# A change to a kernel

A Trainium2 kernel in raw Bass. Each change is traced through the code before it is run; then its result is given, and at the end why.

## The inputs

From the reference program:

~~~python
kernel_name = 'mk_gnn_preln_d2_gnn_r8_dd2f54'
~~~

The reference program's inputs, by name, type and shape:

~~~text
x: float32 [12500, 128]
src: int32 [212500]
dst: int32 [212500]
L0_gnn_w_s: float32 [128, 128]
L0_gnn_w_n: float32 [128, 128]
L1_gnn_W_msg: float32 [128, 128]
L1_gnn_b_msg: float32 [128]
L1_gnn_W_att: float32 [256, 1]
L1_gnn_b_att: float32 [1]
L1_gnn_W_ih: float32 [384, 128]
L1_gnn_b_ih: float32 [384]
L1_gnn_W_hh: float32 [384, 128]
L1_gnn_b_hh: float32 [384]
L1_gnn_gamma: float32 [128]
L1_gnn_beta: float32 [128]
~~~

## The kernel

This version passes the check below. Parts that the changes do not touch are left out, as marked.

~~~python
from contextlib import ExitStack
import concourse.bass as bass
from concourse import mybir
P = 128
D = 128
TPB = 17
STRIDE = 8
MARGIN = 64
ROW1 = 144
LN_EPS = 1e-5
BN_EPS = 1e-5
OFF = float(1 << 20)
GROUPS = ((0, 4), (4, 8), (8, 12), (12, TPB))
STEP_EDGES = TPB * P
ALU = mybir.AluOpType
ACT = mybir.ActivationFunctionType
AX = mybir.AxisListType
F32 = mybir.dt.float32
I32 = mybir.dt.int32
def pairs(eng, count, body, last_apart=False):
    turns = count // 2
    end = turns - 1 if last_apart and turns > 1 else turns
    body(0, 0, True)
    body(1, 1, True)
    if end > 1:
        with eng.Fori(1, end, 1) as turn:
            body(turn * 2, 0, False)
            body(turn * 2 + 1, 1, False)
    if end < turns:
        body(count - 2, 0, False)
        body(count - 1, 1, False)
def gnn_program(nc, x, src, dst, w_s, w_n, w_msg, b_msg, w_att, b_att, w_ih, b_ih, w_hh, b_hh,
                gamma, beta, out):
    N = x.shape[0]
    E = src.shape[0]
    NB = -(-N // P)
    assert NB % 2 == 0 and -(-E // STEP_EDGES) == NB and STRIDE * TPB >= P
    TAIL = N - (NB - 1) * P
    EFULL = E // STEP_EDGES
    ETAIL = E - EFULL * STEP_EDGES
    COLS = MARGIN + NB * P + MARGIN
    LB = 7 if NB % 14 == 0 else NB // 2
    NCH = NB // LB
    TILES = NB * TPB
    TURNS = -(-TPB // 4)
    WIN = STRIDE * (TPB - 1) + P
    PAD0 = EFULL // 32 * 32
    SLOTS = [(j0 + (j0 > 0), j1 + 1) for j0, j1 in GROUPS]
    EDGE_DMAS = ((PAD0 > 0) + EFULL - PAD0 + (ETAIL > 0))
    msg_table = nc.dram_tensor("msg_table", [NB * P, ROW1], F32, kind="Internal").ap()
    x1_rows = nc.dram_tensor("x1_rows", [NB * P, D], F32, kind="Internal").ap()
    h1t_blocks = nc.dram_tensor("h1t_blocks", [NB, D, P], F32, kind="Internal").ap()
    ctx = ExitStack()
    with ctx:
        def sb(name, shape, dt=F32):
            return ctx.enter_context(nc.sbuf_tensor(name, shape, dt))
        def sem(name):
            return ctx.enter_context(nc.semaphore(name))
        agg = sb("agg", [P, COLS])
        adx = sb("adx", [P, COLS])
# ... lines 61 to 63 left out
        rows = sb("rows", [P, 2, TPB, ROW1])
# ... lines 65 to 82 left out
        eps = sb("eps", [P, 1])
# ... lines 84 to 95 left out
        row_stats = sb("row_stats", [P, TPB + 1, 6])
        row_mv = sb("row_mv", [P, TPB + 1, 2])
        row_std = sb("row_std", [P, TPB + 1])
        row_rstd = sb("row_rstd", [P, TPB + 1])
        row_shift = sb("row_shift", [P, TPB + 1])
        h0b = sb("h0b", [P, 2, D])
        h0T = sb("h0T", [D, 2, P])
        aggs = sb("aggs", [D, 2, P])
        x1b = sb("x1b", [P, 2, D])
# ... lines 105 to 112 left out
        STAGED = 4 * STEP_EDGES
# ... lines 114 to 121 left out
        ps = ctx.enter_context(nc.psum_tensor("ps", [P, 8, 512], F32))
        ps_agg = ps[:, 0:2, 0:WIN]
        ps_t = ps[:, 2, :]
# ... lines 125 to 132 left out
        def block_cols(k, w=P):
            return bass.ds(k * P + MARGIN, w)
# ... lines 135 to 138 left out
        gathered = [sem(f"gathered{s}") for s in range(2 * TPB)]
# ... lines 140 to 161 left out
        rstd_ready = [sem(f"rstd_ready{g}") for g in range(len(GROUPS))]
        shift_ready = [sem(f"shift_ready{g}") for g in range(len(GROUPS))]
        rows_normed = [sem(f"rows_normed{g}") for g in range(len(GROUPS))]
        own_waits = sem("own_waits")
        gen_idx = sem("gen_idx")
        gen_ln_dve = sem("gen_ln_dve")
        gen_std = sem("gen_std")
# ... lines 169 to 175 left out
        sel_ready = sem("sel_ready")
        sums_ready = [sem(f"sums_ready{n}") for n in range(2)]
# ... lines 178 to 180 left out
        n0_turned = sem("n0_turned")
        n0_h0T = sem("n0_h0T")
# ... lines 183 to 194 left out
        n0_ad = sem("n0_ad")
# ... lines 196 to 206 left out
        y_scaled = sem("y_scaled")
        y_turned = sem("y_turned")
        y_added = sem("y_added")
        block = ctx.enter_context(nc.Block())
        @block.sync
        def _(sp):
            for to, of, landed in ((e_src_i, src, src_in), (e_dst_i, dst, dst_in)):
                if PAD0:
                    sp.dma_start(to[0:PAD0, :], of[0:PAD0 * STEP_EDGES].rearrange(
                        "(p n) -> p n", n=STEP_EDGES)).then_inc(landed, 16)
                sp.wait_ge(pads_set, 1)
                for q in range(PAD0, EFULL + (ETAIL > 0)):
                    n = STEP_EDGES if q < EFULL else ETAIL
# ... lines 220 to 231 left out
            for to, of in ((weight_s[:], w_s), (weight_n[:], w_n), (weight_m[:, 0:D], w_msg),
# ... lines 233 to 239 left out
                           (b_cols[:, 6:7], gamma.rearrange("(p a) -> p a", a=1)),
                           (b_cols[:, 7:8], beta.rearrange("(p a) -> p a", a=1))):
                sp.dma_start(to, of, allow_slow_non_contiguous=True).then_inc(weights_in, 16)
            def nodes0(k, par, first):
                sp.wait_ge(n0_x1, k + 1)
                sp.dma_start(x1_rows[bass.ds(k * P, P), :], x1b[:, par]).then_inc(x1_out[par], 16)
                sp.wait_ge(n0_h1T, k + 1)
                sp.dma_start(h1t_blocks[bass.ds(k, 1)].rearrange("a f n -> f (a n)"),
                             h1T[:, par]).then_inc(h1t_out[par], 16)
                sp.wait_ge(n0_msg, k + 1)
                sp.dma_start(msg_table[bass.ds(k * P, P), :], msgb[:, par]).then_inc(msg_out[par], 16)
            pairs(sp, NB, nodes0)
            for c in range(2):
                sp.wait_ge(x1_out[c], 16 * (NB // 2))
                sp.wait_ge(h1t_out[c], 16 * (NB // 2))
            def load_h1(k, par):
                sp.dma_start(h1T[:, par], h1t_blocks[bass.ds(k, 1)].rearrange("a f n -> f (a n)")
                             ).then_inc(h1t_in[par], 16)
            load_h1(0, 0)
            load_h1(1, 1)
            def nodes1(k, par, first):
                last = isinstance(k, int) and k >= NB - 2
                if not last:
                    sp.wait_ge(n1_diff, k + 1)
                    load_h1(k + 2, par)
                sp.wait_ge(att_ready[-1], NB if last else k + 2)
                sp.dma_start(adx[:, block_cols(k)], x1_rows[bass.ds(k * P, P), :]).then_inc(x1_in[par], 16)
            pairs(sp, NB, nodes1, last_apart=True)
            def store_y(c, par, first):
                sp.wait_ge(y_added, c + 1)
                last = isinstance(c, int) and c == NCH - 1
                full = LB - 1 if last else LB
                if full:
                    sp.dma_start(out[bass.ds(c * (LB * P), full * P), :].rearrange("(b p) f -> p b f", p=P),
                                 out_s[:, par, 0:full, :]).then_inc(y_out[par], 16)
                if last:
                    sp.dma_start(out[(NB - 1) * P:N, :], out_s[0:TAIL, par, LB - 1, :]
                                 ).then_inc(y_out[par], 16)
            pairs(sp, NCH, store_y, last_apart=True)
            sp.wait_ge(y_out[0], 16 * (NCH // 2))
            sp.wait_ge(y_out[1], 16 * (NCH // 2 + (1 if LB > 1 else 0)))
        TABLES = ((x, D), (msg_table, ROW1))
        @block.gpsimd
        def _(pool):
            nc.gpsimd.memset(ident[:], 0.0).then_inc(zero_set, 1)
            pool.wait_ge(zero_set, 1)
            nc.gpsimd.affine_select(out=ident[:], in_=ident[:], compare_op=ALU.not_equal, fill=1.0, base=0,
                                    pattern=[[-1, P]], channel_multiplier=1).then_inc(consts, 1)
            nc.gpsimd.iota(rowbase_i[:], pattern=[[0, 1]], base=0, channel_multiplier=P).then_inc(consts, 1)
            nc.gpsimd.iota(jbase_i[:], pattern=[[STRIDE, TPB]], base=0, channel_multiplier=0).then_inc(consts, 1)
            nc.gpsimd.iota(select[:, 0].bitcast(I32), pattern=[[STRIDE, TPB], [1, P]], base=-MARGIN,
                           channel_multiplier=0).then_inc(consts, 1)
            nc.gpsimd.iota(blkbase_i[:], pattern=[[P, NB]], base=1 << 20, channel_multiplier=0
                           ).then_inc(consts, 1)
            def gathers(layer, i, par):
                pool.wait_ge(idx_ready, i + (layer * NB + 1)).then_inc(own_waits, 1)
                table, width = TABLES[layer]
                for j in range(TPB):
                    pool.indirect_dma_start(
                        out=rows[:, par, j, 0:width], out_offset=None, in_=table,
                        in_offset=bass.IndirectOffsetOnAxis(ap=idx[:, par, j:j + 1], axis=0)
                    ).then_inc(gathered[par * TPB + j], 16)
            def general(layer):
                table, width = TABLES[layer]
                with pool.If(bad):
                    with pool.Fori(0, TILES, 1) as t:
                        pool.wait_ge(gen_idx, t + (layer * TILES + 1)).then_inc(own_waits, 1)
                        pool.indirect_dma_start(
                            out=gen_row[:, 0:width], out_offset=None, in_=table,
                            in_offset=bass.IndirectOffsetOnAxis(ap=gen_src[:, 0:1], axis=0)
                        ).then_inc(gen_gathered, 16)
                    pool.nop()
            gathers(0, 0, 0)
            gathers(0, 1, 1)
            pool.wait_ge(flag_ready, 1)
            bad = pool.value_load(bad_i[0:1, 0:1], min_val=0, max_val=1)
            general(0)
            with pool.Fori(1, NB // 2, 1) as turn:
                gathers(0, turn * 2, 0)
                gathers(0, turn * 2 + 1, 1)
            for c in range(2):
                pool.wait_ge(msg_out[c], 16 * (NB // 2))
            general(1)
            with pool.Fori(0, NB // 2, 1) as turn:
                gathers(1, turn * 2, 0)
                gathers(1, turn * 2 + 1, 1)
        @block.scalar
        def _(act):
            act.wait_ge(flag_ready, 1)
            bad = act.value_load(bad_i[0:1, 0:1], min_val=0, max_val=1)
            act.wait_ge(weights_ready, 1)
            with act.If(bad):
                with act.Fori(0, TILES, 1) as n:
# ... lines 333 to 336 left out
                    nc.scalar.activation(gen_row[:, 0:D], gen_row[:, 0:D], ACT.Relu, bias=gen_ln[:, 10:11],
                                         scale=gen_ln[:, 9:10]).then_inc(gen_normed, 1)
                act.nop()
            def root(i, g):
                a, b = SLOTS[g]
                act.wait_ge(var_ready[g], i + 1)
                nc.scalar.activation(row_std[:, a:b], row_mv[:, a:b, 1], ACT.Sqrt, bias=eps[:, 0:1]
                                     ).then_inc(std_ready[g], 1)
            def norm(i, par, g):
                act.wait_ge(shift_ready[g], i + 1)
                if g == 0:
                    nc.scalar.activation(h0b[:, par], adx[:, block_cols(i)], ACT.Relu,
                                         bias=row_shift[:, 0:1], scale=row_rstd[:, 0:1])
                for j in range(*GROUPS[g]):
                    last = nc.scalar.activation(rows[:, par, j, 0:D], rows[:, par, j, 0:D], ACT.Relu,
                                                bias=row_shift[:, j + 1:j + 2],
                                                scale=row_rstd[:, j + 1:j + 2])
                last.then_inc(rows_normed[g], 1)
            def keep_sums(k, par):
                act.wait_ge(sums_added[0], NB if isinstance(k, int) and k == NB - 1 else k + 2)
                nc.scalar.copy(aggs[:, par], agg[:, block_cols(k)]).then_inc(n0_agg, 1)
            def std0(k, par):
                act.wait_ge(n0_var, k + 1)
                nc.scalar.activation(nst[:, par, 8:9], nst[:, par, 7:8], ACT.Sqrt, bias=eps[:, 0:1]
                                     ).then_inc(n0_std, 1)
            def keep_h1(k, par):
                act.wait_ge(n0_hT, k + 1)
                if not (isinstance(k, int) and k < 2):
                    act.wait_ge(h1t_out[par], (k - par) * 8)
                nc.scalar.activation(h1T[:, par], ps_h, ACT.Relu).then_inc(n0_h1T, 1)
            def keep_ad(k, par):
                act.wait_ge(n0_proj, k + 1)
                nc.scalar.activation(adx[:, block_cols(k)], ps_a, ACT.Identity,
                                     bias=b_all[:, D:D + 1]).then_inc(n0_ad, 1)
            def step0(i, par, first):
                if not first:
                    keep_sums(i - 2, par)
                root(i, 0)
                root(i, 1)
                norm(i, par, 0)
                if not first:
                    std0(i - 2, par)
                root(i, 2)
                norm(i, par, 1)
                if not first:
                    keep_h1(i - 2, par)
                    keep_ad(i - 2, par)
                root(i, 3)
                norm(i, par, 2)
                norm(i, par, 3)
                act.wait_ge(n0_turned, i + 1)
                nc.scalar.copy(h0T[:, par], ps_t[:, 0:P]).then_inc(n0_h0T, 1)
            pairs(act, NB, step0)
            for stage in (keep_sums, std0, keep_h1, keep_ad):
                stage(NB - 2, 0)
                stage(NB - 1, 1)
            act.wait_ge(n0_ad, NB)
            with act.If(bad):
                with act.Fori(0, TILES, 1) as t:
                    act.wait_ge(gen_gathered, t * 16 + 16 * (TILES + 1))
                    with act.Fori(0, NB, 1) as k:
                        act.wait_ge(gen_add, t * NB + (k + TILES * NB))
                        nc.scalar.activation(gate[:, 0], adx[:, block_cols(k)], ACT.Sigmoid,
                                             bias=gen_row[:, D:D + 1]).then_inc(gen_sig, 1)
                act.wait_ge(gen_add, 2 * TILES * NB)
                act.nop()
            def gates1(k, par):
                act.wait_ge(n1_gates, k + 1)
                nc.scalar.activation(rz[:, par, 0], ps_g1[par][:, 0:P], ACT.Sigmoid, bias=b_rz[:, 0:1])
                nc.scalar.activation(rz[:, par, 1], ps_g1[par][:, P:2 * P], ACT.Sigmoid, bias=b_rz[:, 1:2]
                                     ).then_inc(n1_rz, 1)
            def cand1(k, par):
                act.wait_ge(n1_pre, k + 1)
                nc.scalar.activation(tmp[:, par, 2], tmp[:, par, 1], ACT.Tanh, bias=b_cols[:, 2:3]
                                     ).then_inc(n1_cand, 1)
# ... lines 412 to 432 left out
            def scale(c, par, first):
                if not first:
                    act.wait_ge(y_turned, c - 1)
                nc.scalar.activation(y_s[:, par], agg[:, bass.ds(c * (LB * P) + MARGIN, LB * P)].rearrange(
                    "p (b n) -> p b n", n=P), ACT.Identity, bias=bn[:, 5:6], scale=bn[:, 4:5]
                ).then_inc(y_scaled, 1)
            pairs(act, NCH, scale)
        @block.vector
        def _(dve):
# ... lines 442 to 461 left out
            def turned_tiles():
                for q in range(0, TPB, 4):
                    n = turned[0]
                    turned[0] += 1
                    dve.wait_ge(edges_turned, n + 1)
                    yield q, min(4, TPB - q), ps[:, n % 2, :].rearrange("p (j s) -> p j s", s=P)
# ... lines 468 to 514 left out
            def general(layer):
                base = layer * TILES
                with dve.If(bad):
                    with dve.Fori(0, NB, 1) as i:
                        for j in range(TPB):
                            n = i * TPB + (j + base)
                            v.tensor_copy(gen_src[:, 0:1], srcT[:, bass.ds(i, 1), j])
                            v.tensor_tensor(gen_dst[:, 0:1], dstT[:, bass.ds(i, 1), j],
                                            blkbase[:, bass.ds(i, 1)], ALU.add).then_inc(gen_idx, 1)
                            dve.wait_ge(gen_idx, n + 1).then_inc(own_waits, 1)
                            if layer == 0:
                                dve.wait_ge(gen_gathered, n * 16 + 16).then_inc(own_waits, 1)
                                v.bn_stats(gen_ln[:, 0:6], gen_row[:, 0:D]).then_inc(gen_ln_dve, 1)
                                dve.wait_ge(gen_ln_dve, n * 4 + 1).then_inc(own_waits, 1)
                                v.bn_aggr(gen_ln[:, 6:8], gen_ln[:, 0:6]).then_inc(gen_ln_dve, 1)
                                dve.wait_ge(gen_std, n + 1)
                                v.reciprocal(gen_ln[:, 9:10], gen_ln[:, 8:9]).then_inc(gen_ln_dve, 1)
                                dve.wait_ge(gen_ln_dve, n * 4 + 3)
                                v.scalar_tensor_tensor(out=gen_ln[:, 10:11], in0=gen_ln[:, 6:7], scalar=-1.0,
                                                       in1=gen_ln[:, 9:10], op0=ALU.mult, op1=ALU.mult
                                                       ).then_inc(gen_ln_dve, 1)
                            with dve.Fori(0, NB, 1) as k:
                                u = n * NB + (k + 1)
                                if layer == 0:
                                    v.tensor_scalar(select[:, 0, 0], win[:, MARGIN // STRIDE], gen_dst[:, 0:1],
                                                    None, ALU.is_equal).then_inc(gen_sel, 1)
                                else:
                                    dve.wait_ge(gen_sig, u - TILES * NB)
                                    v.scalar_tensor_tensor(
                                        out=select[:, 0, 0], in0=win[:, MARGIN // STRIDE],
                                        scalar=gen_dst[:, 0:1], in1=gate[:, 0], op0=ALU.is_equal,
                                        op1=ALU.mult).then_inc(gen_sel, 1)
                                dve.wait_ge(gen_sel, u)
                                v.tensor_scalar(gen_dst[:, 0:1], gen_dst[:, 0:1], float(P), None,
                                                ALU.subtract).then_inc(gen_next, 1)
                                dve.wait_ge(gen_mm, u)
                                v.tensor_tensor(agg[:, block_cols(k)], agg[:, block_cols(k)], ps_g, ALU.add
                                                ).then_inc(gen_add, 1)
                                dve.wait_ge(gen_next, u)
                                dve.wait_ge(gen_add, u)
                    dve.nop()
            def add_sums(layer, i, par, first):
                dve.wait_ge(sums_ready[layer], i + 1)
                if not (isinstance(i, int) and i == 0):
                    dve.wait_ge(sums_added[layer], i)
                to = agg[:, bass.ds(i * P, WIN)]
                v.tensor_tensor(to, to, ps_agg[:, par], ALU.add).then_inc(sums_added[layer], 1)
            def next_indices(i, par):
                v.tensor_copy(idx[:, par, :], srcT[:, bass.ds(i + 2, 1), :].rearrange("p s j -> p (s j)")
                              ).then_inc(idx_ready, 1)
            def stats(i, par, g):
                a, b = SLOTS[g]
                if g == 0:
                    v.bn_stats(row_stats[:, 0, :], adx[:, block_cols(i)])
                for j in range(*GROUPS[g]):
                    dve.wait_ge(gathered[par * TPB + j], (i - par) * 8 + 16)
                    last = v.bn_stats(row_stats[:, j + 1, :], rows[:, par, j, 0:D])
                last.then_inc(stats_done[g], 1)
                dve.wait_ge(stats_done[g], i + 1).then_inc(own_waits, 1)
                for slot in range(a, b):
                    last = v.bn_aggr(row_mv[:, slot, :], row_stats[:, slot, :])
                last.then_inc(var_ready[g], 1)
            def shifts(i, g):
                a, b = SLOTS[g]
                dve.wait_ge(std_ready[g], i + 1)
                v.reciprocal(row_rstd[:, a:b], row_std[:, a:b]).then_inc(rstd_ready[g], 1)
                dve.wait_ge(rstd_ready[g], i + 1)
                v.scalar_tensor_tensor(out=row_shift[:, a:b], in0=row_mv[:, a:b, 0], scalar=-1.0,
                                       in1=row_rstd[:, a:b], op0=ALU.mult, op1=ALU.mult
                                       ).then_inc(shift_ready[g], 1)
            def residual0(k, par):
                dve.wait_ge(n0_conv, k + 1)
                if not (isinstance(k, int) and k < 2):
                    dve.wait_ge(x1_out[par], (k - par) * 8)
                v.scalar_tensor_tensor(out=x1b[:, par], in0=ps_c[:, 0:D], scalar=0.0,
                                       in1=adx[:, block_cols(k)], op0=ALU.max, op1=ALU.add
                                       ).then_inc(n0_x1, 1)
                v.tensor_copy(agg[:, block_cols(k)], zeros[:])
                dve.wait_ge(n0_x1, k + 1)
                v.bn_stats(nst[:, par, 0:6], x1b[:, par]).then_inc(n0_stats, 1)
                dve.wait_ge(n0_stats, k + 1).then_inc(own_waits, 1)
                v.bn_aggr(nst[:, par, 6:8], nst[:, par, 0:6]).then_inc(n0_var, 1)
            def norm0(k, par):
                dve.wait_ge(n0_std, k + 1)
                v.reciprocal(nst[:, par, 9:10], nst[:, par, 8:9]).then_inc(n0_rstd, 1)
                dve.wait_ge(n0_rstd, k + 1)
                v.tensor_scalar(hnb[:, par], x1b[:, par], nst[:, par, 6:7], nst[:, par, 9:10],
                                ALU.subtract, ALU.mult).then_inc(n0_norm, 1)
            def message0(k, par):
                dve.wait_ge(n0_proj, k + 1)
                if not (isinstance(k, int) and k < 2):
                    dve.wait_ge(msg_out[par], (k - par) * 8)
                v.tensor_tensor(msgb[:, par, 0:D + 1], ps_m[:, 0:D + 1], b_msg_all[:], ALU.add
                                ).then_inc(n0_msg, 1)
            def step0(i, par, first):
                stats(i, par, 0)
                v.tensor_tensor(select[:, par], dstT[:, bass.ds(i, 1), :].rearrange("p s j -> p (s j)")
                                .unsqueeze(2).to_broadcast([P, TPB, P]), win[:], ALU.is_equal
                                ).then_inc(sel_ready, 1)
                stats(i, par, 1)
                shifts(i, 0)
                if not first:
                    residual0(i - 2, par)
                stats(i, par, 2)
                shifts(i, 1)
                if not first:
                    norm0(i - 2, par)
                stats(i, par, 3)
                shifts(i, 2)
                shifts(i, 3)
                if not first:
                    message0(i - 2, par)
                add_sums(0, i, par, first)
                next_indices(i, par)
            dve.wait_ge(x_in, 16 * (NCH + (LB > 1)))
            general(0)
            pairs(dve, NB, step0)
            for stage in (residual0, norm0, message0):
                stage(NB - 2, 0)
                stage(NB - 1, 1)
            def mix1(k, par):
                dve.wait_ge(n1_rz, k + 1)
                v.scalar_tensor_tensor(out=tmp[:, par, 0], in0=ps_g1[par][:, 2 * P:3 * P],
                                       scalar=b_cols[:, 5:6], in1=rz[:, par, 0], op0=ALU.add, op1=ALU.mult
                                       ).then_inc(n1_rh, 1)
                dve.wait_ge(n1_rh, k + 1)
                v.tensor_tensor(tmp[:, par, 1], tmp[:, par, 0], ps_g1[par][:, 3 * P:4 * P], ALU.add
                                ).then_inc(n1_pre, 1)
            def update1(k, par, width=P):
                dve.wait_ge(n1_cand, k + 1)
                v.tensor_tensor(tmp[:, par, 3], h1T[:, par], tmp[:, par, 2], ALU.subtract
                                ).then_inc(n1_diff, 1)
                dve.wait_ge(n1_diff, k + 1)
                v.tensor_tensor(tmp[:, par, 0], tmp[:, par, 3], rz[:, par, 1], ALU.mult).then_inc(n1_zd, 1)
                dve.wait_ge(n1_zd, k + 1)
                v.tensor_tensor(agg[:, block_cols(k)], tmp[:, par, 2], tmp[:, par, 0], ALU.add
                                ).then_inc(n1_hnew, 1)
                dve.wait_ge(n1_hnew, k + 1)
                v.bn_stats(bst[:, bass.ds(k, 1), :].rearrange("p s c -> p (s c)"),
                           agg[:, block_cols(k, width)]).then_inc(n1_bst, 1)
# ... lines 655 to 688 left out
            def residual(c, par, first):
                dve.wait_ge(y_turned, c + 1)
                if not first:
                    dve.wait_ge(y_out[par], (c - par) * 8)
                v.tensor_tensor(out_s[:, par].rearrange("p b f -> p (b f)"), ps_y[par],
                                adx[:, bass.ds(c * (LB * D) + MARGIN, LB * D)], ALU.add).then_inc(y_added, 1)
            pairs(dve, NCH, residual)
        @block.tensor
        def _(pe):
            t = nc.tensor
            def turn_edges(of, n0):
                for n in range(n0, n0 + TURNS):
                    if n >= 2:
                        pe.wait_ge(edges_kept, n - 1)
                    for j in range((n - n0) * 4, min(TPB, (n - n0) * 4 + 4)):
                        last = t.transpose(ps[:, n % 2, j % 4 * P:j % 4 * P + NB],
                                           of[0:NB, j * P:(j + 1) * P], ident[0:NB, 0:NB])
                    last.then_inc(edges_turned, 1)
# ... lines 707 to 722 left out
            def general(layer):
                with pe.If(bad):
                    with pe.Fori(0, TILES, 1) as n:
                        if layer == 0:
                            pe.wait_ge(gen_normed, n + 1).then_inc(own_waits, 1)
                        else:
                            pe.wait_ge(gen_gathered, n * 16 + 16 * (TILES + 1)).then_inc(own_waits, 1)
                        with pe.Fori(0, NB, 1) as k:
                            pe.wait_ge(gen_sel, n * NB + (k + (layer * TILES * NB + 1)))
                            t.matmul(ps_g, lhsT=gen_row[:, 0:D], rhs=select[:, 0, 0], start=True, stop=True
                                     ).then_inc(gen_mm, 1)
                    pe.nop()
            def sums(layer, i, par, j):
                return t.matmul(ps_agg[:, par, STRIDE * j:STRIDE * j + P], lhsT=rows[:, par, j, 0:D],
                                rhs=select[:, par, j], start=(j == 0), stop=(j == TPB - 1),
                                skip_group_check=True)
            def free_sums(layer, i):
                if not (isinstance(i, int) and i < 2):
                    pe.wait_ge(sums_added[layer], i - 1)
                elif layer == 1:
                    pe.wait_ge(sums_added[0], NB)
            def turn_h0(k, par):
                if not (isinstance(k, int) and k == 0):
                    pe.wait_ge(n0_h0T, k)
                t.transpose(ps_t[:, 0:P], h0b[:, par], ident[:]).then_inc(n0_turned, 1)
            def conv(k, par):
                pe.wait_ge(n0_h0T, k + 1)
                pe.wait_ge(n0_agg, k + 1)
                if not (isinstance(k, int) and k == 0):
                    pe.wait_ge(n0_x1, k)
                t.matmul(ps_c[:, 0:D], lhsT=h0T[:, par], rhs=weight_s[:], start=True, stop=False)
                t.matmul(ps_c[:, 0:D], lhsT=aggs[:, par], rhs=weight_n[:], start=False, stop=True
                         ).then_inc(n0_conv, 1)
            def turn_norm(k, par):
                pe.wait_ge(n0_norm, k + 1)
                if not (isinstance(k, int) and k == 0):
                    pe.wait_ge(n0_h1T, k)
                t.transpose(ps_h, hnb[:, par], ident[:]).then_inc(n0_hT, 1)
            def project(k, par):
                pe.wait_ge(n0_h1T, k + 1)
                if not (isinstance(k, int) and k == 0):
                    pe.wait_ge(n0_msg, k)
                    pe.wait_ge(n0_ad, k)
                t.matmul(ps_m[:, 0:D + 1], lhsT=h1T[:, par], rhs=weight_m[:], start=True, stop=True)
                t.matmul(ps_a, lhsT=att_d_all[:], rhs=h1T[:, par], start=True, stop=True
                         ).then_inc(n0_proj, 1)
            def step0(i, par, first):
                free_sums(0, i)
                if not first:
                    conv(i - 2, par)
                pe.wait_ge(sel_ready, i + 1)
                for g, (j0, j1) in enumerate(GROUPS):
                    pe.wait_ge(rows_normed[g], i + 1)
                    for j in range(j0, j1):
                        last = sums(0, i, par, j)
                    if not first and g == 0:
                        turn_norm(i - 2, par)
                    if not first and g == 1:
                        project(i - 2, par)
                last.then_inc(sums_ready[0], 1)
                turn_h0(i, par)
            general(0)
            pairs(pe, NB, step0)
            for stage in (conv, turn_norm, project):
                stage(NB - 2, 0)
                stage(NB - 1, 1)
            def gates(k, par):
                pe.wait_ge(sums_added[1], NB if isinstance(k, int) and k == NB - 1 else k + 2)
                pe.wait_ge(h1t_in[par], (k - par) * 8 + 16)
                block = agg[:, block_cols(k)]
                for g in range(2):
                    t.matmul(ps_g1[par][:, g * P:(g + 1) * P], lhsT=w_gates[:, g], rhs=block, start=True, stop=False)
                    t.matmul(ps_g1[par][:, g * P:(g + 1) * P], lhsT=w_gates[:, 3 + g], rhs=h1T[:, par],
                             start=False, stop=True)
                t.matmul(ps_g1[par][:, 2 * P:3 * P], lhsT=w_gates[:, 5], rhs=h1T[:, par], start=True, stop=True)
                t.matmul(ps_g1[par][:, 3 * P:4 * P], lhsT=w_gates[:, 2], rhs=block, start=True, stop=True
                         ).then_inc(n1_gates, 1)
            def step1(i, par, first):
                free_sums(1, i)
                for g, (j0, j1) in enumerate(GROUPS):
                    pe.wait_ge(att_ready[g], i + 1)
                    for j in range(j0, j1):
                        last = sums(1, i, par, j)
                    if not first and g == 0:
                        gates(i - 2, par)
                last.then_inc(sums_ready[1], 1)
# ... lines 809 to 812 left out
            def turn_y(c, par, first):
                pe.wait_ge(y_scaled, c + 1)
                if not first:
                    pe.wait_ge(y_added, c - 1)
                for b in range(LB):
                    last = t.transpose(ps_y[par][:, b * P:(b + 1) * P], y_s[:, par, b, :], ident[:])
                last.then_inc(y_turned, 1)
            pairs(pe, NCH, turn_y)
_INS = ["x", "src", "dst", "L0_gnn_w_s", "L0_gnn_w_n", "L1_gnn_W_msg", "L1_gnn_b_msg", "L1_gnn_W_att",
        "L1_gnn_b_att", "L1_gnn_W_ih", "L1_gnn_b_ih", "L1_gnn_W_hh", "L1_gnn_b_hh", "L1_gnn_gamma",
        "L1_gnn_beta"]
def kernel(**inputs):
# ... lines 825 to 829 left out
    for name in _INS:
        a = np.ascontiguousarray(inputs[name])
        arrays[f"in_{name}"] = a
        args.append(nc.dram_tensor(f"in_{name}", a.shape, mybir.dt.from_np(a.dtype), kind="ExternalInput").ap())
    shape = arrays["in_x"].shape
    out = nc.dram_tensor("out_0", shape, F32, kind="ExternalOutput").ap()
# ... lines 836 to 839 left out
~~~

## The check

Each version is built for the chip and then run in the instruction-level simulator with its race detector on. The run must end, and the outputs must be finite and agree with the reference within bounds. A version can fail by a data race, a semaphore race, a deadlock, NaN or inf, wrong values, a read of memory that it has not written, or a refusal by the build. The simulator fills memory that was never written with NaN and refuses most reads of bytes that still belong to an earlier tile.

## Change 1, to the kernel above

~~~diff
--- before.py
+++ after.py
@@ -47,6 +47,8 @@
     PAD0 = EFULL // 32 * 32
     SLOTS = [(j0 + (j0 > 0), j1 + 1) for j0, j1 in GROUPS]
     EDGE_DMAS = ((PAD0 > 0) + EFULL - PAD0 + (ETAIL > 0))
+    RAW = min(2 + NCH, NB)
+    h0_table = nc.dram_tensor("h0_table", [NB * P, D], F32, kind="Internal").ap()
     msg_table = nc.dram_tensor("msg_table", [NB * P, ROW1], F32, kind="Internal").ap()
     x1_rows = nc.dram_tensor("x1_rows", [NB * P, D], F32, kind="Internal").ap()
     h1t_blocks = nc.dram_tensor("h1t_blocks", [NB, D, P], F32, kind="Internal").ap()
@@ -98,6 +100,10 @@
         row_std = sb("row_std", [P, TPB + 1])
         row_rstd = sb("row_rstd", [P, TPB + 1])
         row_shift = sb("row_shift", [P, TPB + 1])
+        chunk_stats = sb("chunk_stats", [P, LB, 6])
+        chunk_mv = sb("chunk_mv", [P, LB, 2])
+        chunk_sc = sb("chunk_sc", [P, 3, LB])
+        h0s = sb("h0s", [P, 2, LB, D])
         h0b = sb("h0b", [P, 2, D])
         h0T = sb("h0T", [D, 2, P])
         aggs = sb("aggs", [D, 2, P])
@@ -162,6 +168,13 @@
         rstd_ready = [sem(f"rstd_ready{g}") for g in range(len(GROUPS))]
         shift_ready = [sem(f"shift_ready{g}") for g in range(len(GROUPS))]
         rows_normed = [sem(f"rows_normed{g}") for g in range(len(GROUPS))]
+        chunk_stats_done = sem("chunk_stats_done")
+        chunk_var = sem("chunk_var")
+        chunk_std = sem("chunk_std")
+        chunk_rstd = sem("chunk_rstd")
+        chunk_shift = sem("chunk_shift")
+        chunk_normed = sem("chunk_normed")
+        h0_out = [sem(f"h0_out{c}") for c in range(2)]
         own_waits = sem("own_waits")
         gen_idx = sem("gen_idx")
         gen_ln_dve = sem("gen_ln_dve")
@@ -207,6 +220,14 @@
         y_scaled = sem("y_scaled")
         y_turned = sem("y_turned")
         y_added = sem("y_added")
+        def adx_chunk(c, b):
+            return adx[:, bass.ds(c * (LB * D) + (MARGIN + b * D), D)]
+        def raw_and_table_steps(eng, raw_step, table_step):
+            pairs(eng, RAW, raw_step)
+            if RAW < NB:
+                with eng.Fori(RAW // 2, NB // 2, 1) as turn:
+                    table_step(turn * 2, 0)
+                    table_step(turn * 2 + 1, 1)
         block = ctx.enter_context(nc.Block())
         @block.sync
         def _(sp):
@@ -240,7 +261,7 @@
                            (b_cols[:, 6:7], gamma.rearrange("(p a) -> p a", a=1)),
                            (b_cols[:, 7:8], beta.rearrange("(p a) -> p a", a=1))):
                 sp.dma_start(to, of, allow_slow_non_contiguous=True).then_inc(weights_in, 16)
-            def nodes0(k, par, first):
+            def nodes0(k, par, table=False):
                 sp.wait_ge(n0_x1, k + 1)
                 sp.dma_start(x1_rows[bass.ds(k * P, P), :], x1b[:, par]).then_inc(x1_out[par], 16)
                 sp.wait_ge(n0_h1T, k + 1)
@@ -248,7 +269,16 @@
                              h1T[:, par]).then_inc(h1t_out[par], 16)
                 sp.wait_ge(n0_msg, k + 1)
                 sp.dma_start(msg_table[bass.ds(k * P, P), :], msgb[:, par]).then_inc(msg_out[par], 16)
-            pairs(sp, NB, nodes0)
+                if table:
+                    sp.wait_ge(chunk_normed, k + 1)
+                    sp.dma_start(h0_table[bass.ds(k * (LB * P), LB * P), :].rearrange(
+                        "(b p) f -> p b f", p=P), h0s[:, par]).then_inc(h0_out[par], 16)
+            with sp.Fori(0, (RAW - 2) // 2, 1) as turn:
+                nodes0(turn * 2, 0, True)
+                nodes0(turn * 2 + 1, 1, True)
+            with sp.Fori((RAW - 2) // 2, NB // 2, 1) as turn:
+                nodes0(turn * 2, 0)
+                nodes0(turn * 2 + 1, 1)
             for c in range(2):
                 sp.wait_ge(x1_out[c], 16 * (NB // 2))
                 sp.wait_ge(h1t_out[c], 16 * (NB // 2))
@@ -278,7 +308,6 @@
             pairs(sp, NCH, store_y, last_apart=True)
             sp.wait_ge(y_out[0], 16 * (NCH // 2))
             sp.wait_ge(y_out[1], 16 * (NCH // 2 + (1 if LB > 1 else 0)))
-        TABLES = ((x, D), (msg_table, ROW1))
         @block.gpsimd
         def _(pool):
             nc.gpsimd.memset(ident[:], 0.0).then_inc(zero_set, 1)
@@ -291,16 +320,14 @@
                            channel_multiplier=0).then_inc(consts, 1)
             nc.gpsimd.iota(blkbase_i[:], pattern=[[P, NB]], base=1 << 20, channel_multiplier=0
                            ).then_inc(consts, 1)
-            def gathers(layer, i, par):
+            def gathers(layer, i, par, table, width):
                 pool.wait_ge(idx_ready, i + (layer * NB + 1)).then_inc(own_waits, 1)
-                table, width = TABLES[layer]
                 for j in range(TPB):
                     pool.indirect_dma_start(
                         out=rows[:, par, j, 0:width], out_offset=None, in_=table,
                         in_offset=bass.IndirectOffsetOnAxis(ap=idx[:, par, j:j + 1], axis=0)
                     ).then_inc(gathered[par * TPB + j], 16)
-            def general(layer):
-                table, width = TABLES[layer]
+            def general(layer, table, width):
                 with pool.If(bad):
                     with pool.Fori(0, TILES, 1) as t:
                         pool.wait_ge(gen_idx, t + (layer * TILES + 1)).then_inc(own_waits, 1)
@@ -309,20 +336,26 @@
                             in_offset=bass.IndirectOffsetOnAxis(ap=gen_src[:, 0:1], axis=0)
                         ).then_inc(gen_gathered, 16)
                     pool.nop()
-            gathers(0, 0, 0)
-            gathers(0, 1, 1)
+            gathers(0, 0, 0, x, D)
+            gathers(0, 1, 1, x, D)
             pool.wait_ge(flag_ready, 1)
             bad = pool.value_load(bad_i[0:1, 0:1], min_val=0, max_val=1)
-            general(0)
-            with pool.Fori(1, NB // 2, 1) as turn:
-                gathers(0, turn * 2, 0)
-                gathers(0, turn * 2 + 1, 1)
+            general(0, x, D)
+            with pool.Fori(1, RAW // 2, 1) as turn:
+                gathers(0, turn * 2, 0, x, D)
+                gathers(0, turn * 2 + 1, 1, x, D)
+            if RAW < NB:
+                for c in range(2):
+                    pool.wait_ge(h0_out[c], 16 * (NCH // 2))
+                with pool.Fori(RAW // 2, NB // 2, 1) as turn:
+                    gathers(0, turn * 2, 0, h0_table, D)
+                    gathers(0, turn * 2 + 1, 1, h0_table, D)
             for c in range(2):
                 pool.wait_ge(msg_out[c], 16 * (NB // 2))
-            general(1)
+            general(1, msg_table, ROW1)
             with pool.Fori(0, NB // 2, 1) as turn:
-                gathers(1, turn * 2, 0)
-                gathers(1, turn * 2 + 1, 1)
+                gathers(1, turn * 2, 0, msg_table, ROW1)
+                gathers(1, turn * 2 + 1, 1, msg_table, ROW1)
         @block.scalar
         def _(act):
             act.wait_ge(flag_ready, 1)
@@ -337,21 +370,38 @@
                     nc.scalar.activation(gen_row[:, 0:D], gen_row[:, 0:D], ACT.Relu, bias=gen_ln[:, 10:11],
                                          scale=gen_ln[:, 9:10]).then_inc(gen_normed, 1)
                 act.nop()
-            def root(i, g):
-                a, b = SLOTS[g]
+            def root(i, g, own_only=False):
+                a, b = (0, 1) if own_only else SLOTS[g]
                 act.wait_ge(var_ready[g], i + 1)
                 nc.scalar.activation(row_std[:, a:b], row_mv[:, a:b, 1], ACT.Sqrt, bias=eps[:, 0:1]
                                      ).then_inc(std_ready[g], 1)
-            def norm(i, par, g):
+            def norm(i, par, g, own_only=False):
                 act.wait_ge(shift_ready[g], i + 1)
                 if g == 0:
-                    nc.scalar.activation(h0b[:, par], adx[:, block_cols(i)], ACT.Relu,
-                                         bias=row_shift[:, 0:1], scale=row_rstd[:, 0:1])
-                for j in range(*GROUPS[g]):
-                    last = nc.scalar.activation(rows[:, par, j, 0:D], rows[:, par, j, 0:D], ACT.Relu,
-                                                bias=row_shift[:, j + 1:j + 2],
-                                                scale=row_rstd[:, j + 1:j + 2])
+                    last = nc.scalar.activation(h0b[:, par], adx[:, block_cols(i)], ACT.Relu,
+                                                bias=row_shift[:, 0:1], scale=row_rstd[:, 0:1])
+                if not own_only:
+                    for j in range(*GROUPS[g]):
+                        last = nc.scalar.activation(rows[:, par, j, 0:D], rows[:, par, j, 0:D], ACT.Relu,
+                                                    bias=row_shift[:, j + 1:j + 2],
+                                                    scale=row_rstd[:, j + 1:j + 2])
                 last.then_inc(rows_normed[g], 1)
+            def keep_h0(i, par):
+                act.wait_ge(n0_turned, i + 1)
+                nc.scalar.copy(h0T[:, par], ps_t[:, 0:P]).then_inc(n0_h0T, 1)
+            def chunk_root(c):
+                act.wait_ge(chunk_var, c + 1)
+                nc.scalar.activation(chunk_sc[:, 0], chunk_mv[:, :, 1], ACT.Sqrt, bias=eps[:, 0:1]
+                                     ).then_inc(chunk_std, 1)
+            def chunk_norm(c, par):
+                act.wait_ge(chunk_shift, c + 1)
+                if not (isinstance(c, int) and c < 2):
+                    act.wait_ge(h0_out[par], (c - par) * 8)
+                for b in range(LB):
+                    last = nc.scalar.activation(
+                        h0s[:, par, b, :], adx_chunk(c, b), ACT.Relu,
+                        bias=chunk_sc[:, 2, b:b + 1], scale=chunk_sc[:, 1, b:b + 1])
+                last.then_inc(chunk_normed, 1)
             def keep_sums(k, par):
                 act.wait_ge(sums_added[0], NB if isinstance(k, int) and k == NB - 1 else k + 2)
                 nc.scalar.copy(aggs[:, par], agg[:, block_cols(k)]).then_inc(n0_agg, 1)
@@ -368,25 +418,37 @@
                 act.wait_ge(n0_proj, k + 1)
                 nc.scalar.activation(adx[:, block_cols(k)], ps_a, ACT.Identity,
                                      bias=b_all[:, D:D + 1]).then_inc(n0_ad, 1)
-            def step0(i, par, first):
+            def raw_step(i, par, first):
                 if not first:
                     keep_sums(i - 2, par)
                 root(i, 0)
                 root(i, 1)
                 norm(i, par, 0)
-                if not first:
-                    std0(i - 2, par)
                 root(i, 2)
                 norm(i, par, 1)
                 if not first:
+                    chunk_root(i - 2)
+                root(i, 3)
+                if not first:
+                    std0(i - 2, par)
+                norm(i, par, 2)
+                if not first:
                     keep_h1(i - 2, par)
+                norm(i, par, 3)
+                if not first:
                     keep_ad(i - 2, par)
-                root(i, 3)
-                norm(i, par, 2)
-                norm(i, par, 3)
-                act.wait_ge(n0_turned, i + 1)
-                nc.scalar.copy(h0T[:, par], ps_t[:, 0:P]).then_inc(n0_h0T, 1)
-            pairs(act, NB, step0)
+                keep_h0(i, par)
+                if not first:
+                    chunk_norm(i - 2, par)
+            def table_step(i, par):
+                keep_sums(i - 2, par)
+                root(i, 0, True)
+                norm(i, par, 0, True)
+                std0(i - 2, par)
+                keep_h0(i, par)
+                keep_h1(i - 2, par)
+                keep_ad(i - 2, par)
+            raw_and_table_steps(act, raw_step, table_step)
             for stage in (keep_sums, std0, keep_h1, keep_ad):
                 stage(NB - 2, 0)
                 stage(NB - 1, 1)
@@ -562,26 +624,44 @@
             def next_indices(i, par):
                 v.tensor_copy(idx[:, par, :], srcT[:, bass.ds(i + 2, 1), :].rearrange("p s j -> p (s j)")
                               ).then_inc(idx_ready, 1)
-            def stats(i, par, g):
-                a, b = SLOTS[g]
+            def stats(i, par, g, own_only=False):
+                a, b = (0, 1) if own_only else SLOTS[g]
                 if g == 0:
-                    v.bn_stats(row_stats[:, 0, :], adx[:, block_cols(i)])
-                for j in range(*GROUPS[g]):
-                    dve.wait_ge(gathered[par * TPB + j], (i - par) * 8 + 16)
-                    last = v.bn_stats(row_stats[:, j + 1, :], rows[:, par, j, 0:D])
+                    last = v.bn_stats(row_stats[:, 0, :], adx[:, block_cols(i)])
+                if not own_only:
+                    for j in range(*GROUPS[g]):
+                        dve.wait_ge(gathered[par * TPB + j], (i - par) * 8 + 16)
+                        last = v.bn_stats(row_stats[:, j + 1, :], rows[:, par, j, 0:D])
                 last.then_inc(stats_done[g], 1)
                 dve.wait_ge(stats_done[g], i + 1).then_inc(own_waits, 1)
                 for slot in range(a, b):
                     last = v.bn_aggr(row_mv[:, slot, :], row_stats[:, slot, :])
                 last.then_inc(var_ready[g], 1)
-            def shifts(i, g):
-                a, b = SLOTS[g]
+            def shifts(i, g, own_only=False):
+                a, b = (0, 1) if own_only else SLOTS[g]
                 dve.wait_ge(std_ready[g], i + 1)
                 v.reciprocal(row_rstd[:, a:b], row_std[:, a:b]).then_inc(rstd_ready[g], 1)
                 dve.wait_ge(rstd_ready[g], i + 1)
                 v.scalar_tensor_tensor(out=row_shift[:, a:b], in0=row_mv[:, a:b, 0], scalar=-1.0,
                                        in1=row_rstd[:, a:b], op0=ALU.mult, op1=ALU.mult
                                        ).then_inc(shift_ready[g], 1)
+            def chunk_stat(c):
+                if not (isinstance(c, int) and c == 0):
+                    dve.wait_ge(chunk_normed, c)
+                for b in range(LB):
+                    last = v.bn_stats(chunk_stats[:, b, :], adx_chunk(c, b))
+                last.then_inc(chunk_stats_done, 1)
+                dve.wait_ge(chunk_stats_done, c + 1).then_inc(own_waits, 1)
+                for b in range(LB):
+                    last = v.bn_aggr(chunk_mv[:, b, :], chunk_stats[:, b, :])
+                last.then_inc(chunk_var, 1)
+            def chunk_shifts(c):
+                dve.wait_ge(chunk_std, c + 1)
+                v.reciprocal(chunk_sc[:, 1], chunk_sc[:, 0]).then_inc(chunk_rstd, 1)
+                dve.wait_ge(chunk_rstd, c + 1)
+                v.scalar_tensor_tensor(out=chunk_sc[:, 2], in0=chunk_mv[:, :, 0], scalar=-1.0,
+                                       in1=chunk_sc[:, 1], op0=ALU.mult, op1=ALU.mult
+                                       ).then_inc(chunk_shift, 1)
             def residual0(k, par):
                 dve.wait_ge(n0_conv, k + 1)
                 if not (isinstance(k, int) and k < 2):
@@ -606,11 +686,13 @@
                     dve.wait_ge(msg_out[par], (k - par) * 8)
                 v.tensor_tensor(msgb[:, par, 0:D + 1], ps_m[:, 0:D + 1], b_msg_all[:], ALU.add
                                 ).then_inc(n0_msg, 1)
-            def step0(i, par, first):
-                stats(i, par, 0)
+            def select_windows(i, par):
                 v.tensor_tensor(select[:, par], dstT[:, bass.ds(i, 1), :].rearrange("p s j -> p (s j)")
                                 .unsqueeze(2).to_broadcast([P, TPB, P]), win[:], ALU.is_equal
                                 ).then_inc(sel_ready, 1)
+            def raw_step(i, par, first):
+                stats(i, par, 0)
+                select_windows(i, par)
                 stats(i, par, 1)
                 shifts(i, 0)
                 if not first:
@@ -618,17 +700,29 @@
                 stats(i, par, 2)
                 shifts(i, 1)
                 if not first:
+                    chunk_stat(i - 2)
+                stats(i, par, 3)
+                if not first:
                     norm0(i - 2, par)
-                stats(i, par, 3)
                 shifts(i, 2)
                 shifts(i, 3)
                 if not first:
+                    chunk_shifts(i - 2)
                     message0(i - 2, par)
                 add_sums(0, i, par, first)
                 next_indices(i, par)
+            def table_step(i, par):
+                stats(i, par, 0, True)
+                select_windows(i, par)
+                shifts(i, 0, True)
+                residual0(i - 2, par)
+                norm0(i - 2, par)
+                message0(i - 2, par)
+                add_sums(0, i, par, False)
+                next_indices(i, par)
             dve.wait_ge(x_in, 16 * (NCH + (LB > 1)))
             general(0)
-            pairs(dve, NB, step0)
+            raw_and_table_steps(dve, raw_step, table_step)
             for stage in (residual0, norm0, message0):
                 stage(NB - 2, 0)
                 stage(NB - 1, 1)
@@ -742,6 +836,7 @@
                 elif layer == 1:
                     pe.wait_ge(sums_added[0], NB)
             def turn_h0(k, par):
+                pe.wait_ge(rows_normed[0], k + 1)
                 if not (isinstance(k, int) and k == 0):
                     pe.wait_ge(n0_h0T, k)
                 t.transpose(ps_t[:, 0:P], h0b[:, par], ident[:]).then_inc(n0_turned, 1)
@@ -766,7 +861,7 @@
                 t.matmul(ps_m[:, 0:D + 1], lhsT=h1T[:, par], rhs=weight_m[:], start=True, stop=True)
                 t.matmul(ps_a, lhsT=att_d_all[:], rhs=h1T[:, par], start=True, stop=True
                          ).then_inc(n0_proj, 1)
-            def step0(i, par, first):
+            def raw_step(i, par, first):
                 free_sums(0, i)
                 if not first:
                     conv(i - 2, par)
@@ -775,14 +870,28 @@
                     pe.wait_ge(rows_normed[g], i + 1)
                     for j in range(j0, j1):
                         last = sums(0, i, par, j)
-                    if not first and g == 0:
+                    if not first and g == 1:
                         turn_norm(i - 2, par)
-                    if not first and g == 1:
+                    if not first and g == 2:
                         project(i - 2, par)
                 last.then_inc(sums_ready[0], 1)
                 turn_h0(i, par)
+            def table_step(i, par):
+                free_sums(0, i)
+                conv(i - 2, par)
+                pe.wait_ge(sel_ready, i + 1)
+                for j in range(TPB):
+                    pe.wait_ge(gathered[par * TPB + j], (i - par) * 8 + 16)
+                    last = sums(0, i, par, j)
+                    if j == 2:
+                        turn_h0(i, par)
+                    if j == 7:
+                        turn_norm(i - 2, par)
+                    if j == 11:
+                        project(i - 2, par)
+                last.then_inc(sums_ready[0], 1)
             general(0)
-            pairs(pe, NB, step0)
+            raw_and_table_steps(pe, raw_step, table_step)
             for stage in (conv, turn_norm, project):
                 stage(NB - 2, 0)
                 stage(NB - 1, 1)
~~~

### Trace

1. Hunks in order.
 - `RAW`, `h0_table`: new DRAM table [NB*P, D].
 - Buffers `chunk_stats`, `chunk_mv`, `chunk_sc`, `h0s` [P,2,LB,D], and the `chunk_*` and `h0_out` semaphores.
 - `adx_chunk`: columns `c*LB*D + MARGIN + b*D`. `raw_and_table_steps` splits the layer 0 loop at RAW.
 - sync: `nodes0` stores `h0s` to `h0_table` for k < RAW-2.
 - gpsimd: table passed as an argument; steps from RAW on gather `h0_table` after `h0_out`.
 - scalar: `root`/`norm` gain `own_only`; `chunk_root`, `chunk_norm` and `keep_h0` are new; the raw order changes and `table_step` is added.
 - vector: `chunk_stat`, `chunk_shifts`, `select_windows`, `table_step`.
 - tensor: `turn_h0` waits on `rows_normed[0]`; `turn_norm` and `project` move one group later; `table_step` waits on `gathered`.

2. Sizes. With LB = 7, `h0s` is 2*7*128*4 = 7168 bytes per partition, and the other new buffers total 42+14+21 floats, 308 bytes. The full SBUF list is partly left out, so no total can be formed. If NB = 28 (illustration), NCH = 4 and RAW = 6: chunks 0..3 are handled in steps 2..5, and table steps are 6..27.

3. Is `h0_table` complete before it is gathered? `nodes0(..., True)` runs for k = 0..RAW-3 = 0..3, two stores per parity, each adding 16. The pool waits for `16 * (NCH // 2)` = 32 on both. That is the full count, so all stores have landed.

4. Can the stores starve? k = 3 needs `n0_x1`, `n0_h1T`, `n0_msg` >= 4 and `chunk_normed` >= 4, all produced in step 5, whose gathers come from `x` and were issued earlier. The pool waits only before step 6. Nothing in step 5 needs a step 6 gather, so there is no cycle.

5. Raw step 2 across engines. The vector order is stats 0, 1, shifts 0, residual0(0), stats 2, shifts 1, chunk_stat(0), stats 3, norm0(0), shifts 2, 3, chunk_shifts(0), message0(0). Scalar runs root 0, 1, norm 0, root 2, norm 1, chunk_root(0), root 3, std0(0), norm 2. `norm0` needs `n0_std`, given by std0, whose `n0_var` came from residual0. `turn_norm(0)` sits after group 1 and `project(0)` after group 2, whose `rows_normed[2]` is given before keep_h1(0). keep_ad(0) comes after norm 3. Every wait has an earlier producer.

6. Table step 6. PE waits `gathered[par*TPB+j]` >= (6-0)*8+16 = 64, the fourth gather in parity 0 (steps 0, 2, 4, 6). It cannot be met by step 4's 48. `turn_h0` at j == 2 waits `rows_normed[0]` >= 7; own-only norm increments it once. Group 0's `stats_done`, `var_ready`, `std_ready`, `rstd_ready` and `shift_ready` each gain one per step too. `next_indices` follows `add_sums`, whose `sums_ready` means that the gathers and matmuls of this parity finished, so `idx` and `rows` are free for reuse.

7. `chunk_sc` and `h0s` reuse. `chunk_stat(c)` waits `chunk_normed` >= c, so the scale columns were consumed. For c = 2, `chunk_norm` waits `h0_out[0]` >= 16, the store of chunk 0. For c = 3, `h0_out[1]` >= 16. Both close.

8. Does `adx` still hold x when the chunks read it? `keep_ad(k)` writes `adx[:, block_cols(k)]`, columns k*128+64 onward. In raw step 2 the scalar order ends `keep_ad(i - 2, par)`, `keep_h0(i, par)`, `chunk_norm(i - 2, par)`. keep_ad(0) writes columns 64..191. `adx_chunk(0, 0)` starts at 0+64+0 = 64, width 128: exactly those columns. `chunk_norm(0)` then reads attention projections in place of x. The other chunks: c = 1 reads blocks 7..13 while blocks 0 and 1 are overwritten, and c = 2 reads 14..20. Only chunk 0, block 0 overlaps.

9. Are the write and the read at columns 64..191 ordered? keep_ad(0) increments `n0_ad`. After it, scalar waits `n0_turned` >= 3 and `chunk_shift` >= 1. `n0_turned` comes from PE: turn_h0(2) waits `rows_normed[0]` and `n0_h0T` >= 2; project(0) is k == 0 and skips its `n0_ad` wait. project(1), which waits `n0_ad` >= 1, belongs to step 3. `chunk_shift` comes from the vector engine, which printed layer 0 lines never make wait on `n0_ad`. keep_h0's own `n0_h0T` increment is not waited on by scalar before the read. So no completion of keep_ad(0) is observed before the Relu reads it.

10. Does being on one queue settle it? The Trainium skill says of VectorE that a same-engine read-after-write needs a semaphore, and cites a ScalarE accumulator output read stale as the next op's scale. FIFO issue is not completion. An intervening op narrowed the effect on VectorE silicon, but it is not a semaphore edge. The kernel's own scalar code has `act.wait_ge(n0_ad, NB)` before its general block reads `adx`, a wait on increments scalar itself made. Such a wait is missing here.

11. Would values be right if the write had completed? No. `chunk_stat(0)` took mean and variance of x for block 0 before `norm0(0)`, hence before keep_ad(0), and they would be applied to projections. Rows 0..127 of `h0_table` are wrong in either case, and sources in block 0 are gathered from step RAW on. That is finite wrong data, seen only in the output.

12. Forecast. Two consequences share one place. The unordered write and read of `adx[:, 64:192]` occur on every schedule in raw step 2, before any output is compared, and the race detector should name them there. Should it accept queue order on the scalar engine, wrong values would follow. The data race ranks first.

Verdict before the run: it fails with a data race (chance of passing: 3 in 100).

### Result

The version failed with a data race.

~~~text
RaceCondition: Single-core race (core 0)
READ(adx) without proper synchronization with prior op WRITE(adx) which is Activation instruction #73, but this READ is only synchronized with Activation instructions through #72.
Prior Instruction I-1011 : ACT Activation out=[dt.float32@adx_set:R[Activation_tmp_1009][[12672, 128], [1, 128]]] in=[dt.float32@ps_set+3072:[[4096, 128], [1, 128]], dt.float32@b_all_set+128:[[129, 128], [1, 1]], 1, 0] func=ActivationFunctionType.Identity  update:S[n0_ad]++1
Current Instruction I-1024 : ACT Activation out=[dt.float32@h0s_set:[[1792, 128], [1, 128]]] in=[dt.float32@adx_set:R[Activation_tmp_1022][[12672, 128], [1, 128]], dt.float32@chunk_sc_set+14:[[21, 128], [1, 1]], dt.float32@chunk_sc_set+7:[[21, 128], [1, 1]], 0] func=ActivationFunctionType.Relu 
~~~

## Trying a fix

Steps 8 and 9 found it: WRITE #73, I-1011, is `keep_ad(0)` updating `n0_ad`; READ I-1024 is `chunk_norm(0)` at `b` = 0, with `chunk_sc` offsets 14 and 7. The raw x must be read first, so the repair reorders them and waits on `chunk_normed`.

~~~diff
--- before.py
+++ after.py
@@ -436,9 +436,9 @@
                     keep_h1(i - 2, par)
                 norm(i, par, 3)
-                if not first:
+                keep_h0(i, par)
+                if not first:
+                    chunk_norm(i - 2, par)
+                    act.wait_ge(chunk_normed, i - 1)
                     keep_ad(i - 2, par)
-                keep_h0(i, par)
-                if not first:
-                    chunk_norm(i - 2, par)
             def table_step(i, par):
                 keep_sums(i - 2, par)
~~~

`chunk_norm(0)` now reads x, and its last Relu raises `chunk_normed` to 1 before `keep_ad(0)` may overwrite block 0; later chunks count i - 1 likewise. `chunk_shift` needs neither `keep_ad` nor `n0_ad` of the same step, and `project` needs only the previous step's, so no cycle forms. No space is added. The table steps, which the stopped run had not reached, are the remaining risk, but their printed counts close. Chance of passing: 86 in 100.

The patched version passed the check.

The run confirms that the patch cures the fault: the chunk reads x and the projection overwrites it afterwards. The patched version was not run on a chip. Whether the order alone would pass without the added wait was not tested. The patch gives up an overlap: `keep_ad` now follows `keep_h0` and waits for all the Relus of `chunk_norm`, though only chunk 0 shares a block with it. The passing run shows no other fault.

## Why change 1 failed

The message supplies the rule: queue order on one engine does not order the completion of a write before a later read. A wait on a count that the write raises would have ordered the pair, but block 0 would then hold projections, so the order itself had to change.

Before the change layer 0 read no chunk of `adx`: `norm` read block i, while `keep_ad` wrote block i - 2. On a chip a completed write would put projections into rows 0..127 of `h0_table` (not run).

The trace in hindsight. Steps 8 and 9 decided it.

Step 9 is false in "project(0) is k == 0 and skips its `n0_ad` wait": inside `Fori`, `i - 2` is no Python int, so the wait is issued as `n0_ad` >= 0, which is met at once and orders nothing.

Step 10 is false in "An intervening op narrowed the effect": the Trainium skill (VectorE) says that one intervening op removed it in that measurement.

The result settles step 12's doubt: queue order on the scalar engine was not accepted. Step 11 goes too far in "in either case": a read that came before the write landed would still see x, and rows 0..127 would be right. The same limit holds for step 8's "then reads attention projections in place of x". Its wrong values remain not run; the patched version does not have them, since it reads block 0 before `keep_ad(0)`. Step 2 could form no SBUF total from the printed lines; the passing build settles that space suffices.

To carry over. When a change adds a later, wider read of a buffer that is overwritten in place, compute which blocks each early read covers against those already overwritten, first trip included, and look for a wait on completion even when both instructions are on the same engine.
